# A change to a kernel

A Trainium2 kernel in Tile for eight cores. Each change is traced through the code before it is run; then its result is given, and at the end why.

## The inputs

From the reference program:

~~~python
kernel_name = 'mk_xattn_ffn_d1_seqx_r4_634a4f'
~~~

The reference program's inputs, by name, type and shape, before any split over the cores:

~~~text
x: bfloat16 [8, 256, 512]
ctx_2048: bfloat16 [8, 256, 512]
L0_xattn_time_decay: bfloat16 [512]
L0_xattn_time_first: bfloat16 [512]
L0_ffn_gate_weight: bfloat16 [64, 512]
L0_ffn_Wg: bfloat16 [64, 352, 512]
L0_ffn_Wu: bfloat16 [64, 352, 512]
L0_ffn_Wd: bfloat16 [64, 512, 352]
L0_ffn_Sg: bfloat16 [704, 512]
L0_ffn_Su: bfloat16 [704, 512]
L0_ffn_Sd: bfloat16 [512, 704]
~~~

## The kernel

This version passes the check below.

~~~python
import numpy as np
from concourse import mybir
import concourse.bass as bass
from concourse.kernels.custom_comms.mesh import tile_mesh_einops_device
from concourse.libnrt import PhysicalAddress
from concourse.replica_groups import get_dma_mask_from_physical, logical_to_physical_core_id
bf = mybir.dt.bfloat16
f32 = mybir.dt.float32
i32 = mybir.dt.int32
u32 = mybir.dt.uint32
A = mybir.AluOpType
AF = mybir.ActivationFunctionType
AX = mybir.AxisListType
E8 = ("core_a", "core_b", "hbm")
RG = [list(range(8))]
NEG = -1e38
NT = 2048
DUM = 192
def input_shard_spec():
    return {
        "x": (E8, None, None),
        "ctx_2048": (E8, None, None),
        "L0_ffn_Wg": (E8, None, None),
        "L0_ffn_Wu": (E8, None, None),
        "L0_ffn_Wd": (E8, None, None),
    }
def _const_table():
    r = np.arange(128)
    R, e, h = r // 16, (r // 2) % 8, r % 2
    j = 2 * R + h
    mprev = ((e[:, None] == e[None, :]) & (j[:, None] < j[None, :])).astype(np.float32)
    esel = (e[:, None] == np.arange(8)[None, :]).astype(np.float32)
    cols = np.stack([e * 4096.0, np.where(j == 15, (e + 1) * 4096.0, 0.0), j * 1.0], 1)
    q = np.arange(16)
    p = (q[None, :] % 2) * 96 + r[:, None]
    m191 = (p == 191).astype(np.float32)
    sdum = np.where(m191 > 0, NT + DUM - 1, 0)
    return np.concatenate([mprev, esel, cols, p, m191, sdum, 1 - m191], 1).astype(np.float32)
def kernel(tc, ins, outs):
    nc = tc.nc
    x, ctx = ins["x"], ins["ctx_2048"]
    Wg, Wu, Wd = ins["L0_ffn_Wg"], ins["L0_ffn_Wu"], ins["L0_ffn_Wd"]
    Sg, Su, Sd = ins["L0_ffn_Sg"], ins["L0_ffn_Su"], ins["L0_ffn_Sd"]
    gate, td, tf = ins["L0_ffn_gate_weight"], ins["L0_xattn_time_decay"], ins["L0_xattn_time_first"]
    out = outs[0]
    V, S, G, PE = nc.vector, nc.scalar, nc.gpsimd, nc.tensor
    with (
        tc.tile_pool(name="c", bufs=1) as cp,
        tc.tile_pool(name="w", bufs=1) as wp,
        tc.tile_pool(name="dram", bufs=1, space=bass.MemoryType.DRAM) as dp,
        tc.tile_pool(name="ps", bufs=1, space=bass.MemoryType.PSUM) as pp,
        tc.tile_pool(name="r", bufs=2) as rp,
    ):
        kpc = tc.tile_pool(name="k", bufs=1)
        kp = kpc.__enter__()
        def ps(tag, bufs, shape, dt=f32):
            return pp.tile(shape, dt, tag=tag, bufs=bufs, name=f"ps{tag}")
        def after(later, earlier):
            tc.add_manual_dep(later if isinstance(later, mybir.Instruction) else later.ins, earlier.ins.name,
                              mybir.DependencyInfo(mybir.DependencyClass.NoSync, mybir.DependencyReason.DATA), reason="queue order")
        def exchange(out_ap, in_ap, stream, behind=None, trail=None, sizes=None, **pattern):
            with tc.collective(replica_groups=RG, shared_outs=[out_ap], sems=1, stream=stream) as cc:
                if behind is not None:
                    after(cc.barrier_signals[0], behind)
                inc = cc.remote_dma_broadcast_einops(out_ap, in_ap, remote_sem=cc.sems[0], sizes=sizes, **pattern)
                if trail is not None:
                    after(cc.triggers[-1], trail)
                cc.wait_inc(cc.sems[0], inc, acquire=[out_ap])
            return cc.triggers[-1]
        class Queue:
            gate = last = None
            def group(self):
                self.gate = self.last
            def _put(self, i):
                if self.gate is not None:
                    after(i, self.gate)
                self.last = i
                return i
            def matmul(self, *a, **k):
                return self._put(nc.tensor.matmul(*a, **k))
            def transpose(self, *a, **k):
                return self._put(nc.tensor.transpose(*a, **k))
        PQ = Queue()
        PA = lambda shape, dt=f32: ps("A", 3, shape, dt)
        PT = lambda shape, dt=f32: ps("T", 1, shape, dt)
        PL = lambda shape, dt=f32: ps("L", 2, shape, dt)
        PO = lambda shape, dt=f32: ps("O", 2, shape, dt)
        S.preload_act_table_set("natural_log_exp_and_others")
        xT = cp.tile([128, 4, 256], bf, name="xT")
        vT = cp.tile([128, 4, 256], bf, name="vT")
        gTb = cp.tile([128, 4, 64], bf, name="gTb")
        nc.sync.dma_start_transpose(out=xT[:], in_=x[0, :, :])
        nc.sync.dma_start_transpose(out=vT[:], in_=ctx[0, :, :])
        nc.sync.dma_start_transpose(out=gTb[:], in_=gate[:, :])
        wu8 = cp.tile([8, 128], bf, name="wu8")
        S.dma_start(out=wu8[0:4, :], in_=td.rearrange("(k p) -> k p", p=128))
        S.dma_start(out=wu8[4:8, :], in_=tf.rearrange("(k p) -> k p", p=128))
        tab = nc.inline_tensor(_const_table(), name="xconst")
        NCOL = 128 + 8 + 3 + 64
        ct = cp.tile([128, NCOL], f32, name="ct")
        S.dma_start(out=ct[:], in_=tab[:, :])
        esel, ecol = ct[:, 128:136], ct[:, 136:139]
        pcon, m191, sdum, n191 = (ct[0:96, 139 + 16 * i:155 + 16 * i] for i in range(4))
        ones = cp.tile([128, 128], bf, name="ones")
        V.memset(ones[:], 1.0)
        onem = cp.tile([128, 128], bf, name="onem")
        V.memset(onem[:], 1.0 / 512)
        ident = cp.tile([128, 128], bf, name="ident")
        G.affine_select(out=ident[:], in_=ones[:], compare_op=A.is_equal, fill=0.0, base=0, pattern=[[-1, 128]], channel_multiplier=1)
        triu = cp.tile([128, 128], bf, name="triu")
        G.affine_select(out=triu[:], in_=ones[:], compare_op=A.is_ge, fill=0.0, base=0, pattern=[[1, 128]], channel_multiplier=-1)
        rho = cp.tile([128, 8, 192], f32, name="rho")
        G.iota(rho[:], pattern=[[4096, 8], [1, 192]], base=0, channel_multiplier=0, allow_small_or_imprecise_dtypes=True)
        mprev = cp.tile([128, 128], bf, name="mprev")
        V.tensor_copy(out=mprev[:], in_=ct[:, 0:128])
        eselb = cp.tile([128, 8], bf, name="eselb")
        V.tensor_copy(out=eselb[:], in_=esel)
        epsT = cp.tile([128, 1], f32, name="epsT")
        V.memset(epsT[:], 1e-5)
        yp = dp.tile([NT + DUM, 512], bf, name="yp")
        old = dp.tile([8, 512], bf, name="old")
        hd = dp.tile([NT + DUM, 512], bf, name="hd")
        sgT = wp.tile([128, 4, 704], bf, name="sgT")
        suT = wp.tile([128, 4, 704], bf, name="suT")
        sdT = wp.tile([128, 6, 512], bf, name="sdT")
        nc.sync.dma_start_transpose(out=sgT[:], in_=Sg[:, :])
        nc.sync.dma_start_transpose(out=suT[:], in_=Su[:, :])
        nc.sync.dma_start_transpose(out=sdT[:, 0:5, :], in_=Sd[:, 0:640])
        nc.sync.dma_start_transpose(out=sdT[:, 5:6, :], in_=Sd[:, 576:704])
        wgT = [wp.tile([128, 4, 2, 352], bf, name=f"wg{e}") for e in range(4)]
        wuT = [wp.tile([128, 4, 2, 352], bf, name=f"wu{e}") for e in range(4)]
        wdT = [wp.tile([128, 3, 2, 512], bf, name=f"wd{e}") for e in range(4)]
        load_chain = []
        def load_pair(i, behind=None):
            es = slice(2 * i, 2 * i + 2)
            wd = Wd[es].rearrange("e c m -> (e c) m")
            for dst, src in ((wgT[i][:].rearrange("p k e m -> p k (e m)"), Wg[es].rearrange("e m c -> (e m) c")),
                             (wuT[i][:].rearrange("p k e m -> p k (e m)"), Wu[es].rearrange("e m c -> (e m) c")),
                             (wdT[i][:, 0:2].rearrange("p k e c -> p k (e c)"), wd[:, 0:256]),
                             (wdT[i][:, 2:3].rearrange("p k e c -> p k (e c)"), wd[:, 224:352])):
                load = nc.sync.dma_start_transpose(out=dst, in_=src)
                if load_chain:
                    after(load, load_chain[-1])
                load_chain.append(load)
                if behind is not None and not (i == 2 and len(load_chain) == 9):
                    tc.add_manual_dep(load.ins, behind.ins.name, mybir.DependencyInfo(mybir.DependencyClass.Sync, mybir.DependencyReason.DATA),
                                      reason="the first gathers go ahead of the remaining weights")
        load_pair(0)
        load_pair(1)
        zt = cp.tile([128, 1024], bf, name="zt")
        V.memset(zt[:], 0.0)
        nc.sync.dma_start(out=yp[0:NT, :].rearrange("(i p k) c -> p i (k c)", p=128, k=2), in_=zt[:].unsqueeze(1).to_broadcast([128, 8, 1024]))
        nc.sync.dma_start(out=yp[NT:NT + DUM, :].rearrange("(p k) c -> p (k c)", p=96), in_=zt[0:96, :])
        nc.sync.dma_start(out=hd[NT:NT + DUM, :].rearrange("(p k) c -> p (k c)", p=96), in_=zt[0:96, :])
        wups = PL([128, 8], bf)
        PE.transpose(wups[:], wu8[:], ident[0:8, 0:8])
        wu = cp.tile([128, 8], f32, name="wu")
        S.activation(out=wu[:, 4:8], in_=wups[:, 4:8], func=AF.Copy)
        nw = cp.tile([128, 4], f32, name="nw")
        S.activation(out=nw[:], in_=wups[:, 0:4], func=AF.Exp)
        S.activation(out=wu[:, 0:4], in_=nw[:], func=AF.Copy, scale=-1.0)
        nu = cp.tile([128, 4], f32, name="nu")
        S.activation(out=nu[:], in_=wups[:, 4:8], func=AF.Copy, scale=-1.0)
        kk = kp.tile([128, 4, 256], f32, name="kk")
        xc = kp.tile([128, 4, 256], f32, name="xc")
        sq = kp.tile([128, 4, 256], bf, name="sq")
        rs = kp.tile([128, 256], f32, name="rs")
        mp = PA([128, 256])
        for k in range(4):
            PE.matmul(mp[:], lhsT=onem[:], rhs=xT[:, k, :], start=(k == 0), stop=(k == 3))
        vp = PA([128, 256])
        for k in range(4):
            V.tensor_tensor(out=xc[:, k, :], in0=xT[:, k, :], in1=mp[:], op=A.subtract)
            S.activation(out=sq[:, k, :], in_=xc[:, k, :], func=AF.Square)
            PE.matmul(vp[:], lhsT=onem[:], rhs=sq[:, k, :], start=(k == 0), stop=(k == 3))
        S.activation(out=rs[:], in_=vp[:], func=AF.Ln, bias=epsT[:])
        S.activation(out=rs[:], in_=rs[:], func=AF.Exp, scale=-0.5)
        for k in range(4):
            V.tensor_tensor(out=kk[:, k, :], in0=xc[:, k, :], in1=rs[:], op=A.mult)
        gmp = PL([128, 64])
        for k in range(4):
            PE.matmul(gmp[:], lhsT=onem[:], rhs=gTb[:, k, :], start=(k == 0), stop=(k == 3))
        gc = kp.tile([128, 4, 64], f32, name="gc")
        V.tensor_tensor(out=gc[:], in0=gTb[:], in1=gmp[:].unsqueeze(1).to_broadcast([128, 4, 64]), op=A.subtract)
        ghi = cp.tile([128, 4, 64], bf, name="ghi")
        G.tensor_copy(out=ghi[:], in_=gc[:])
        glo = cp.tile([128, 4, 64], bf, name="glo")
        G.tensor_tensor(out=glo[:], in0=gc[:], in1=ghi[:], op=A.subtract)
        Pp = kp.tile([128, 4, 257], f32, name="Pp")
        Ap = kp.tile([128, 4, 257], f32, name="Ap")
        Bp = kp.tile([128, 4, 257], f32, name="Bp")
        G.memset(Pp[:, :, 0:1], NEG)
        G.memset(Ap[:, :, 0:1], 0.0)
        G.memset(Bp[:, :, 0:1], 0.0)
        x1 = kp.tile([128, 4, 256], f32, name="x1")
        x1b = cp.tile([128, 4, 256], bf, name="x1b")
        x1l = kp.tile([128, 4, 256], bf, name="x1l")
        lgp = PA([128, 2, 64])
        mp2 = PA([128, 256])
        for c in range(4):
            V.tensor_tensor_scan(out=Pp[:, c, 1:257], data0=wu[:, c:c + 1].to_broadcast([128, 256]), data1=kk[:, c, :], initial=NEG, op0=A.add, op1=A.max)
        for c in range(4):
            nw_c, u_c, nu_c = nw[:, c:c + 1], wu[:, 4 + c:5 + c], nu[:, c:c + 1]
            T = lambda nm: rp.tile([128, 256], f32, name=nm, bufs=3)
            s_, dec, d2, e1, e2, ev, n2, den = (T(n) for n in ("s_", "dec", "d2", "e1", "e2", "ev", "n2", "den"))
            G.tensor_tensor(out=s_[:], in0=kk[:, c, :], in1=Pp[:, c, 0:256], op=A.subtract)
            S.activation(out=dec[:], in_=s_[:], func=AF.Relu, bias=nw_c)
            S.activation(out=dec[:], in_=dec[:], func=AF.Exp, scale=-1.0)
            V.tensor_scalar(out=d2[:], in0=s_[:], scalar1=nw_c, scalar2=0.0, op0=A.add, op1=A.min)
            S.activation(out=d2[:], in_=d2[:], func=AF.Exp)
            S.activation(out=e1[:], in_=s_[:], func=AF.Relu, bias=u_c)
            S.activation(out=e1[:], in_=e1[:], func=AF.Exp, scale=-1.0)
            S.activation(out=e2[:], in_=s_[:], func=AF.Relu, bias=nu_c, scale=-1.0)
            S.activation(out=e2[:], in_=e2[:], func=AF.Exp, scale=-1.0)
            V.tensor_tensor_scan(out=Bp[:, c, 1:257], data0=dec[:], data1=d2[:], initial=0.0, op0=A.mult, op1=A.add)
            V.tensor_tensor(out=ev[:], in0=d2[:], in1=vT[:, c, :], op=A.mult)
            V.tensor_tensor_scan(out=Ap[:, c, 1:257], data0=dec[:], data1=ev[:], initial=0.0, op0=A.mult, op1=A.add)
            G.tensor_tensor(out=den[:], in0=e1[:], in1=Bp[:, c, 0:256], op=A.mult)
            G.tensor_tensor(out=den[:], in0=den[:], in1=e2[:], op=A.add)
            S.activation(out=den[:], in_=den[:], func=AF.Ln)
            S.activation(out=den[:], in_=den[:], func=AF.Exp, scale=-1.0)
            wkv_pool = G.tensor_tensor(out=n2[:], in0=e2[:], in1=vT[:, c, :], op=A.mult)
            V.tensor_tensor(out=e1[:], in0=e1[:], in1=Ap[:, c, 0:256], op=A.mult)
            V.tensor_tensor(out=n2[:], in0=n2[:], in1=e1[:], op=A.add)
            V.tensor_tensor(out=n2[:], in0=n2[:], in1=den[:], op=A.mult)
            V.tensor_tensor(out=x1[:, c, :], in0=n2[:], in1=xT[:, c, :], op=A.add)
            S.activation(out=x1b[:, c, :], in_=x1[:, c, :], func=AF.Copy)
            (V if c == 3 else G).tensor_tensor(out=x1l[:, c, :], in0=x1[:, c, :], in1=x1b[:, c, :], op=A.subtract)
            PE.matmul(mp2[:], lhsT=onem[:], rhs=x1b[:, c, :], start=(c == 0), stop=(c == 3))
            for a, b in ((x1b, ghi), (x1b, glo), (x1l, ghi)):
                for t in range(2):
                    PE.matmul(lgp[:, t, :], lhsT=a[:, c, t * 128:(t + 1) * 128], rhs=b[:, c, :], start=(c == 0 and b is ghi and a is x1b and t == 0), stop=(c == 3 and a is x1l and t == 1))
        xc2, sq2 = xc, sq
        vp2 = PA([128, 256])
        vtp = PL([128, 2])
        for k in range(4):
            V.tensor_tensor(out=xc2[:, k, :], in0=x1[:, k, :], in1=mp2[:], op=A.subtract)
            S.activation(out=sq2[:, k, :], in_=xc2[:, k, :], func=AF.Square)
            PE.matmul(vp2[:], lhsT=onem[:], rhs=sq2[:, k, :], start=(k == 0), stop=(k == 3))
        for t in range(2):
            for k in range(4):
                PE.matmul(vtp[:, t:t + 1], lhsT=sq2[:, k, t * 128:(t + 1) * 128], rhs=onem[:, 0:1], start=(k == 0), stop=(k == 3))
        rst = kp.tile([128, 2], f32, name="rst")
        S.activation(out=rst[:], in_=vtp[:], func=AF.Ln, bias=epsT[:])
        S.activation(out=rst[:], in_=rst[:], func=AF.Exp, scale=-0.5)
        rs2 = kp.tile([128, 256], f32, name="rs2")
        S.activation(out=rs2[:], in_=vp2[:], func=AF.Ln, bias=epsT[:])
        S.activation(out=rs2[:], in_=rs2[:], func=AF.Exp, scale=-0.5)
        gm = kp.tile([128, 2, 8], f32, name="gm")
        V.tensor_reduce(out=gm[:].rearrange("p t g -> p (t g)"), in_=lgp[:].rearrange("p t (g e) -> p (t g) e", e=8), axis=AX.X, op=A.max)
        g8 = kp.tile([128, 2, 8], f32, name="g8")
        for t in range(2):
            V.max(out=g8[:, t, :], in_=gm[:, t, :])
        pen = kp.tile([128, 2, 8], f32, name="pen")
        V.tensor_tensor(out=pen[:], in0=gm[:], in1=g8[:, :, 2:3].to_broadcast([128, 2, 8]), op=A.is_ge)
        V.tensor_scalar(out=pen[:], in0=pen[:], scalar1=-1.0, scalar2=1e30, op0=A.add, op1=A.mult)
        ml = kp.tile([128, 2, 64], f32, name="ml")
        V.tensor_tensor(out=ml[:].rearrange("p t (g e) -> p (t g) e", e=8), in0=lgp[:].rearrange("p t (g e) -> p (t g) e", e=8),
                        in1=pen[:].rearrange("p t g -> p (t g)").unsqueeze(2).to_broadcast([128, 16, 8]), op=A.add)
        m8 = kp.tile([128, 2, 8], f32, name="m8")
        for t in range(2):
            V.max(out=m8[:, t, :], in_=ml[:, t, :])
        sel = kp.tile([128, 2, 64], bf, name="sel")
        V.tensor_tensor(out=sel[:], in0=ml[:], in1=m8[:, :, 5:6].to_broadcast([128, 2, 64]), op=A.is_ge)
        nb = kp.tile([128, 2], f32, name="nb")
        nb_op = V.scalar_tensor_tensor(out=nb[:], in0=g8[:, :, 0], scalar=-1.0, in1=rst[:], op0=A.mult, op1=A.mult)
        ex = kp.tile([128, 2, 64], f32, name="ex")
        den_s = kp.tile([128, 2], f32, name="den_s")
        for t in range(2):
            S.activation(out=ex[:, t, :], in_=lgp[:, t, :], func=AF.Exp, scale=rst[:, t:t + 1], bias=nb[:, t:t + 1], accum_out=den_s[:, t:t + 1])
        V.reciprocal(out=den_s[:], in_=den_s[:])
        wsel = kp.tile([128, 2, 64], bf, name="wsel")
        for t in range(2):
            ws_op = V.scalar_tensor_tensor(out=wsel[:, t, :], in0=ex[:, t, :], scalar=den_s[:, t:t + 1], in1=sel[:, t, :], op0=A.mult, op1=A.mult)
        lwp = PO([64, 2, 256])
        for t in range(2):
            PQ.matmul(lwp[:, t, 0:128], lhsT=sel[:, t, :], rhs=triu[:], start=True, stop=True)
            PQ.matmul(lwp[:, t, 128:256], lhsT=wsel[:, t, :], rhs=ident[:], start=True, stop=True)
        LW = cp.tile([64, 2, 256], bf, name="LW")
        lw_dve = V.tensor_copy(out=LW[:, 0, :], in_=lwp[:, 0, :])
        lw_act = S.activation(out=LW[:, 1, :], in_=lwp[:, 1, :], func=AF.Copy)
        X = cp.tile([128, 260], bf, name="X")
        w_sent = exchange(X[:, 0:256], LW[:], "w", behind=wkv_pool, rearrange="R (S e) h f -> S (R e h) f")
        hb = cp.tile([128, 4, 256], bf, name="hb")
        for k in range(4):
            h_op = (G if k == 1 else V).tensor_tensor(out=hb[:, k, :], in0=xc2[:, k, :], in1=rs2[:], op=A.mult)
            if k != 1:
                after(h_op, nb_op)
        htok = cp.tile([128, 2, 512], bf, name="htok")
        for t in range(2):
            tp = (PT if t else PO)([128, 512], bf)
            for k in range(4):
                PQ.transpose(tp[:, k * 128:(k + 1) * 128], hb[:, k, t * 128:(t + 1) * 128], ident[:])
            if t == 0:
                late_act = S.activation(out=htok[:, t, :], in_=tp[:], func=AF.Copy)
                after(late_act, lw_act)
            else:
                after(V.tensor_copy(out=htok[:, t, :], in_=tp[:]), lw_dve)
        exchange(hd[0:NT, :].rearrange("(R k p) f -> R k p f", R=8, k=2), htok[:], "h", behind=wkv_pool, trail=w_sent, repeat="R p k f -> S R k p f")
        kpc.__exit__(None, None, None)
        lpc = tc.tile_pool(name="late", bufs=1, reuse_waits="tile")
        lt = lpc.__enter__()
        sact = cp.tile([128, 6, 256], bf, name="sact")
        base = cp.tile([128, 2, 512], f32, name="base")
        def shared_in(c):
            PQ.group()
            m0 = c * 128 if c < 5 else 576
            gu = PA([128, 2, 256])
            for i, wt in enumerate((sgT, suT)):
                for k in range(4):
                    PQ.matmul(gu[:, i, :], lhsT=wt[:, k, m0:m0 + 128], rhs=hb[:, k, :], start=(k == 0), stop=(k == 3))
            sg = rp.tile([128, 256], bf, name="sg")
            after(S.activation(out=sg[:], in_=gu[:, 0, :], func=AF.Silu), late_act)
            su = rp.tile([128, 256], bf, name="su")
            S.activation(out=su[:], in_=gu[:, 1, :], func=AF.Copy)
            G.tensor_tensor(out=sact[:, c, :], in0=su[:], in1=sg[:], op=A.mult)
        outs_ps = {}
        def shared_out(t, cs=range(6)):
            PQ.group()
            if 0 in cs:
                outs_ps[t] = PO([128, 512])
            o = outs_ps[t]
            tok = slice(t * 128, (t + 1) * 128)
            for c in cs:
                lo = 64 if c == 5 else 0
                PQ.matmul(o[:], lhsT=sact[lo:128, c, tok], rhs=sdT[lo:128, c, :], start=(c == 0), stop=False)
            if 5 in cs:
                for k in range(4):
                    PQ.matmul(o[:, k * 128:(k + 1) * 128], lhsT=x1b[:, k, tok], rhs=ident[:], start=False, stop=(k == 3))
                S.activation(out=base[:, t, :], in_=o[:], func=AF.Copy)
        shared_in(0)
        shared_in(1)
        cnt = cp.tile([128, 1], f32, name="cnt")
        V.tensor_copy(out=cnt[:], in_=X[:, 127:128])
        cps = PT([128, 16])
        PQ.group()
        PQ.matmul(cps[:, 0:1], lhsT=mprev[:], rhs=X[:, 127:128], start=True, stop=True)
        PQ.matmul(cps[:, 8:16], lhsT=X[:, 127:128].to_broadcast([128, 128]), rhs=eselb[:], start=True, stop=True)
        ab = cp.tile([128, 2], f32, name="ab")
        V.tensor_tensor(out=ab[:, 0:1], in0=cps[:, 0:1], in1=ecol[:, 0:1], op=A.add)
        V.tensor_scalar(out=ab[:, 1:2], in0=ab[:, 0:1], scalar1=cnt[:], scalar2=ecol[:, 1:2], op0=A.add, op1=A.max)
        nem = cp.tile([128, 8], f32, name="nem")
        V.tensor_scalar(out=nem[:], in0=cps[:, 8:16], scalar1=-1.0, scalar2=191.0, op0=A.add, op1=A.max)
        V.scalar_tensor_tensor(out=rho[:, :, 191], in0=nem[:], scalar=-191.0, in1=rho[:, :, 191], op0=A.add, op1=A.add)
        V.tensor_scalar(out=X[:, 256:257], in0=cps[:, 0:1], scalar1=-1.0, scalar2=None, op0=A.mult)
        V.scalar_tensor_tensor(out=X[:, 257:258], in0=cps[:, 0:1], scalar=-1.0, in1=X[:, 256:257], op0=A.mult, op1=A.subtract)
        V.tensor_copy(out=X[:, 258:259], in_=ecol[:, 2:3])
        pst = cp.tile([96, 16], f32, name="pst")
        V.tensor_tensor(out=pst[:].rearrange("p (e h) -> p e h", h=2), in0=m191.rearrange("p (e h) -> p e h", h=2),
                        in1=nem[0:96, :].unsqueeze(2).to_broadcast([96, 8, 2]), op=A.mult)
        V.tensor_tensor(out=pst[:], in0=pst[:], in1=pcon, op=A.max)
        thr = cp.tile([128, 1], f32, name="thr")
        V.tensor_scalar(out=thr[:], in0=cps[:, 0:1], scalar1=-1.0, scalar2=192.0, op0=A.mult, op1=A.add)
        oh = cp.tile([128, 8, 192], bf, name="oh")
        tokf = cp.tile([96, 16], f32, name="tokf")
        wsl = cp.tile([96, 16], f32, name="wsl")
        pl = cp.tile([96, 16], f32, name="pl")
        idg = cp.tile([96, 16], i32, name="idg")
        ids = cp.tile([96, 16], i32, name="ids")
        tmp = cp.tile([96, 16], f32, name="tmp")
        chain = []
        def lists(e0, e1):
            es, gs, n = slice(e0, e1), slice(2 * e0, 2 * e1), e1 - e0
            qs = range(2 * e0, 2 * e1)
            ga = rp.tile([128, 2, 192], bf, name="ga")
            first = V.tensor_scalar(out=ga[:, 0:n, :], in0=rho[:, es, :], scalar1=ab[:, 0:1], scalar2=None, op0=A.is_ge)
            if chain:
                after(first, chain[-1])
            chain.append(first)
            V.scalar_tensor_tensor(out=oh[:, es, :], in0=rho[:, es, :], scalar=ab[:, 1:2], in1=ga[:, 0:n, :], op0=A.is_lt, op1=A.mult)
            yield
            lhs = lambda q: oh[:, q // 2, (q % 2) * 96:(q % 2) * 96 + 96]
            sp = PL([96, 4, 4])
            PQ.group()
            for i, q in enumerate(qs):
                PQ.matmul(sp[:, i, 0:3], lhsT=lhs(q), rhs=X[:, 256:259], start=True, stop=True)
            found = V.scalar_tensor_tensor(out=pl[:, gs], in0=sp[:, 0:2 * n, 0], scalar=1.0, in1=pst[:, gs], op0=A.add, op1=A.add)
            after(found, chain[-1])
            V.tensor_tensor(out=pl[:, gs], in0=pl[:, gs], in1=sp[:, 0:2 * n, 1], op=A.add)
            V.tensor_scalar(out=tokf[:, gs], in0=sp[:, 0:2 * n, 2], scalar1=128.0, scalar2=None, op0=A.mult)
            lps = []
            for q0 in range(2 * e0, 2 * e1, 2):
                if q0 > 2 * e0:
                    yield
                    PQ.group()
                lp = PL([96, 2, 256])
                lw = rp.tile([96, 2, 128], f32, name="lw")
                for i in range(2):
                    PQ.matmul(lp[:, i, :], lhsT=lhs(q0 + i), rhs=X[:, 0:256], start=True, stop=True)
                for i in range(2):
                    qc = slice(q0 + i, q0 + i + 1)
                    j1 = rp.tile([96, 128], bf, name="j1")
                    V.tensor_scalar(out=j1[:], in0=lp[:, i, 0:128], scalar1=pl[:, qc], scalar2=0.0, op0=A.is_lt, op1=A.add, accum_out=tmp[:, qc])
                S.activation(out=lw[:], in_=lp[:, :, 128:256], func=AF.Copy)
                lps.append((q0, lp, lw))
            V.tensor_tensor(out=tokf[:, gs], in0=tokf[:, gs], in1=tmp[:, gs], op=A.add)
            V.scalar_tensor_tensor(out=tmp[:, gs], in0=tokf[:, gs], scalar=float(NT), in1=pcon[:, gs], op0=A.is_ge, op1=A.mult)
            V.tensor_tensor(out=tokf[:, gs], in0=tokf[:, gs], in1=tmp[:, gs], op=A.add)
            chain.append(V.tensor_copy(out=idg[:, gs], in_=tokf[:, gs]))
            for q0, lp, lw in lps:
                for i in range(2):
                    qc = slice(q0 + i, q0 + i + 1)
                    j2 = rp.tile([96, 128], bf, name="j2")
                    V.scalar_tensor_tensor(out=j2[:], in0=lp[:, i, 0:128], scalar=pl[:, qc], in1=lw[:, i, :], op0=A.is_equal, op1=A.mult, accum_out=wsl[:, qc])
            V.tensor_tensor(out=wsl[:, gs], in0=wsl[:, gs], in1=m191[:, gs], op=A.max)
            V.tensor_tensor(out=tmp[:, gs], in0=tokf[:, gs], in1=n191[:, gs], op=A.mult)
            V.tensor_tensor(out=ids[:, gs], in0=tmp[:, gs], in1=sdum[:, gs], op=A.add)
            yield
        shared_in(2)
        l01 = lists(0, 2)
        next(l01), next(l01)
        shared_in(3)
        next(l01)
        shared_in(4)
        shared_in(5)
        l23 = lists(2, 4)
        next(l23)
        shared_out(0)
        next(l23)
        shared_out(1, range(0, 2))
        next(l23)
        shared_out(1, range(2, 6))
        gts, bts = {}, {}
        def gather(e):
            gts[e] = []
            for q in (2 * e, 2 * e + 1):
                gt = rp.tile([96, 512], bf, name="gt", bufs=8)
                got = G.indirect_dma_start(out=gt[:], out_offset=None, in_=hd[:, :],
                                           in_offset=bass.IndirectOffsetOnAxis(ap=idg[:, q:q + 1].bitcast(u32), axis=0))
                gts[e].append(gt)
            return got
        def turn(e, behind=None):
            PQ.group()
            bt_ps = PT([128, 4, 192], bf)
            for hh, gt in enumerate(gts.pop(e)):
                for k in range(4):
                    PQ.transpose(bt_ps[:, k, hh * 96:(hh + 1) * 96], gt[:, k * 128:(k + 1) * 128], ident[0:96, 0:96])
            bts[e] = rp.tile([128, 4, 192], bf, name="bt")
            copy = V.tensor_copy(out=bts[e][:], in_=bt_ps[:])
            if behind is not None:
                after(copy, behind)
            chain.append(copy)
        prev = []
        every = [lt.tile([128, 7, 256], bf, name=f"every{i}") for i in range(4)]
        mark = cp.tile([1, 1], f32, name="mark")
        for e in range(4):
            got = gather(e)
            if e == 1:
                marked = G.memset(mark[:], 0.0)
                after(marked, got)
            elif e == 2:
                after(got, marked)
        for i in (2, 3):
            load_pair(i, marked)
        turn(0)
        for e in range(8):
            if e in (0, 2):
                ls = lists(e + 4, e + 6)
                next(ls)
            wg, wu_, wd = (w[e // 2][:, :, e % 2, :] for w in (wgT, wuT, wdT))
            bt = bts.pop(e)
            act = rp.tile([128, 3, 192], bf, name="act")
            sgl = rp.tile([128, 3, 192], bf, name="sgl")
            PQ.group()
            g01, u01, gu2 = PA([128, 2, 192]), PA([128, 2, 192]), PA([128, 2, 192])
            for dst, wt in ((g01, wg), (u01, wu_)):
                for c in range(2):
                    for k in range(4):
                        PQ.matmul(dst[:, c, :], lhsT=wt[:, k, c * 128:(c + 1) * 128], rhs=bt[:, k, :], start=(k == 0), stop=(k == 3))
            for i, wt in enumerate((wg, wu_)):
                for k in range(4):
                    PQ.matmul(gu2[:, i, :], lhsT=wt[:, k, 224:352], rhs=bt[:, k, :], start=(k == 0), stop=(k == 3))
            S.activation(out=sgl[:, 0:2, :], in_=g01[:], func=AF.Silu)
            V.tensor_tensor(out=act[:, 0:2, :], in0=u01[:], in1=sgl[:, 0:2, :], op=A.mult)
            S.activation(out=sgl[:, 2, :], in_=gu2[:, 0, :], func=AF.Silu)
            gated = V.tensor_tensor(out=act[:, 2, :], in0=gu2[:, 1, :], in1=sgl[:, 2, :], op=A.mult)
            if e < 7:
                turn(e + 1, gated)
            if e in (0, 2):
                next(ls)
            PQ.group()
            if 0 < e < 5:
                gather(e + 3)
            cur = []
            for hh in range(2):
                q = 2 * e + hh
                o = PO([96, 512])
                hs = slice(hh * 96, (hh + 1) * 96)
                PQ.matmul(o[:], lhsT=act[:, 0, hs], rhs=wd[:, 0, :], start=True, stop=False)
                PQ.matmul(o[:], lhsT=act[0:96, 1, hs], rhs=wd[0:96, 1, :], start=False, stop=False)
                PQ.matmul(o[:], lhsT=act[:, 2, hs], rhs=wd[:, 2, :], start=False, stop=True)
                ot = rp.tile([96, 512], bf, name="ot", bufs=6)
                if e < 7 or hh == 0:
                    S.activation(out=ot[:], in_=o[:], func=AF.Copy, scale=wsl[:, q:q + 1])
                else:
                    V.tensor_scalar(out=ot[:], in0=o[:], scalar1=wsl[:, q:q + 1], scalar2=None, op0=A.mult)
                if hh == 1:
                    nc.sync.dma_start(out=old[e:e + 1, :], in_=ot[95:96, :])
                sc = G.indirect_dma_start(out=yp[:, :], out_offset=bass.IndirectOffsetOnAxis(ap=ids[:, q:q + 1].bitcast(u32), axis=0),
                                          in_=ot[:], in_offset=None, compute_op=A.add)
                if hh == 1:
                    tc.declare_no_dep(sc.ins, first.ins, reason="the two halves of one expert's slots hold distinct rows")
                first = sc
                for p in prev:
                    tc.add_manual_dep(sc.ins, p.ins.name, mybir.DependencyInfo(mybir.DependencyClass.Sync, mybir.DependencyReason.DATA),
                                      reason="the experts' rows add up one expert after the other")
                cur.append(sc)
            prev = cur
            if e == 5:
                late = sc
            if e in (0, 2):
                next(ls)
            if 2 <= e < 6:
                after(V.memset(every[e - 2][:, 0:4, :], 0.0), gated)
                after(V.memset(every[e - 2][:, 4:7, :], 0.0), gated)
        th = cp.tile([64, 2], f32, name="th")
        exchange(th[:], thr[:], "w", behind=late, sizes={"h": 2, "e": 8}, rearrange="G (S e h) f -> S (G e) (h f)")
        ovf = cp.tile([64, 2, 128], bf, name="ovf")
        for t in range(2):
            V.scalar_tensor_tensor(out=ovf[:, t, :], in0=LW[:, t, 0:128], scalar=th[:, t:t + 1], in1=LW[:, t, 128:256], op0=A.is_ge, op1=A.mult)
        ypv = yp[0:NT, :].rearrange("(S k p) (h c) -> k h S p c", S=8, k=2, h=2)
        ov = out.rearrange("r (k p) (h c) -> k h p r c", p=128, h=2)
        ol = cp.tile([64, 512], bf, name="ol")
        ys = [lt.tile([128, 8, 256], bf, name=f"ys{i}") for i in range(4)]
        warm_ps = PA([128, 512])
        def warm(n):
            PQ.group()
            for _ in range(n):
                PQ.matmul(warm_ps[:], lhsT=ident[:], rhs=zt[:, 0:512], start=True, stop=True)
            PQ.group()
        warm(26)
        fin = [cp.tile([128, 256], bf, name=f"fin{i}") for i in range(4)]
        with tc.collective(replica_groups=RG, shared_outs=[ol[:]] + [t[:] for t in ys + every], sems=9, stream="y") as cc:
            after(cc.barrier_signals[0], late)
            part, done, home = cc.sems[0:4], cc.sems[4], cc.sems[5:9]
            def send(i):
                return cc.remote_dma_broadcast_einops(ys[i][:], ypv[i // 2, i % 2], remote_sem=part[i], local_sem=done, rearrange="R S p c -> S p R c")
            inc_ol = cc.remote_dma_broadcast_einops(ol[:], old[:, :], remote_sem=part[0], local_sem=done, repeat="R e c -> S (R e) c")
            incs = [send(i) for i in range(4)]
            for i in range(4):
                if i == 0:
                    cc.wait_inc(part[0], inc_ol + incs[0], acquire=[ol[:], ys[0][:]])
                else:
                    cc.wait_inc(part[i], incs[i], acquire=[ys[i][:]])
                t, h = i // 2, i % 2
                cs = slice(h * 256, (h + 1) * 256)
                o = PO([128, 256])
                for r in range(8):
                    PQ.matmul(o[:], lhsT=ident[:], rhs=ys[i][:, r, :], start=(r == 0), stop=False)
                PQ.matmul(o[:], lhsT=ovf[:, t, :], rhs=ol[:, cs], start=False, stop=True)
                V.tensor_tensor(out=fin[i][:], in0=o[:], in1=base[:, t, cs], op=A.add)
                for arm in tc.SwitchCoreId([mybir.EngineType.Pool]):
                    me = arm.logical % 8
                    phys = lambda r: logical_to_physical_core_id(arm.logical - me + r, arm.node_id_4)
                    root = phys(0)
                    pa = PhysicalAddress.from_phys(root, node_id=arm.node_id_4)
                    if me:
                        cc.remote_dma(every[i][:, me - 1, :], fin[i][:], remote_sem=home[i], pid=pa.pnc, routing_id=pa.rid,
                                      dma_engine_mask=get_dma_mask_from_physical(arm.pa.phys, root))
                    else:
                        n = sum(bin(get_dma_mask_from_physical(phys(r), root)).count("1") for r in range(1, 8))
                        cc.wait_inc(home[i], n, acquire=[every[i][:]])
            cc.wait_inc(done, 5 * nc.gpsimd.remote_dma_broadcast_local_sem_inc, acquire_for_writing=[old[:, :], yp[0:NT, :]], block_collective=True)
        with tc.If(nc.sync.partition_id() == 0):
            own = lambda i: nc.sync.dma_start(out=ov[i // 2, i % 2][:, 0, :], in_=fin[i][:])
            for i in range(3):
                own(i)
            for i in range(4):
                nc.sync.dma_start(out=ov[i // 2, i % 2][:, 1:8, :], in_=every[i][:])
                if i == 0:
                    own(3)
        lpc.__exit__(None, None, None)
~~~

## The check

Each version is built for the chip and then run in the instruction-level simulator with its race detector on. The run must end, and the outputs must be finite and agree with the reference within bounds. A version can fail by a data race, a semaphore race, a deadlock, NaN or inf, wrong values, a read of memory that it has not written, or a refusal by the build. The simulator fills memory that was never written with NaN and refuses most reads of bytes that still belong to an earlier tile. Tile gives a tile its slot at its first write; tiles of one tag take their slots in the order in which the code first writes them, while other ready work may be reordered; a deadlock over slots is found when the kernel is built. The race detector takes semaphore waits and drains, with what follows from them, as order. Queue order serves between TensorE's matmuls and transposes, except in the row-tile case below; on another engine it does not order a compute instruction's write after an earlier compute instruction's read, whatever the distance. It also counts as data races, when nothing orders them, two engines on one PSUM bank and 32-partition quadrant, reads included; two matmuls from different row tiles of one tiling mode into one bank and quadrant; and two Pool instructions in which different Q7 cores both read or both write the same 16 partitions, the cores being counted from each operand's start partition. A wait on an engine's compute instruction covers its earlier compute instructions. Most reads of SBUF or PSUM bytes last written under another tensor's name are refused, padding included.

## Change 1, to the kernel above

~~~diff
--- before.py
+++ after.py
@@ -16,6 +16,13 @@
 NEG = -1e38
 NT = 2048
 DUM = 192
+WKV_ORDER = (
+        "kk1G kk2V kk0G P2V s2V P0V kk3G f2r2A s0G P3V dm2V P1V dr2A f22A f1r0V dm0V f1r2A d22A de2A s3G s1V B2V f2r0A n2a2G "
+        "d20A dr0A dm3V f20A de0A dm1V ev2G f12A As2V dr1A d23A ev0G As0V de1A d21A f10A B0V f1r1A n2a0G den2G dn22V ev1V ev3G "
+        "ln2A f11A ex2A dr3A f2r1A t10V t12G n2b2G de3A den0V f21A B1V dn20G f1r3A ln0A n2c2G As1V den1V x12V f13A n2b0G ex0A "
+        "f2r3A n2a1G B3V dn21V As3V den3V t11G f23A n2c0G ln1A n2b1V x10V t13V ex1A n2c1V x1b2A dn23G n2a3G x1l2V x11G x1b0A "
+        "x1b1G mm2P x1l1G n2b3V x1l0V mm0P ln3A ex3A n2c3V x13V mm1P x1b3V x1l3V mm3P "
+)
 def input_shard_spec():
     return {
         "x": (E8, None, None),
@@ -112,9 +119,9 @@
         rho = cp.tile([128, 8, 192], f32, name="rho")
         G.iota(rho[:], pattern=[[4096, 8], [1, 192]], base=0, channel_multiplier=0, allow_small_or_imprecise_dtypes=True)
         mprev = cp.tile([128, 128], bf, name="mprev")
-        V.tensor_copy(out=mprev[:], in_=ct[:, 0:128])
+        G.tensor_copy(out=mprev[:], in_=ct[:, 0:128])
         eselb = cp.tile([128, 8], bf, name="eselb")
-        V.tensor_copy(out=eselb[:], in_=esel)
+        G.tensor_copy(out=eselb[:], in_=esel)
         epsT = cp.tile([128, 1], f32, name="epsT")
         V.memset(epsT[:], 1e-5)
         yp = dp.tile([NT + DUM, 512], bf, name="yp")
@@ -152,40 +159,47 @@
         nc.sync.dma_start(out=yp[0:NT, :].rearrange("(i p k) c -> p i (k c)", p=128, k=2), in_=zt[:].unsqueeze(1).to_broadcast([128, 8, 1024]))
         nc.sync.dma_start(out=yp[NT:NT + DUM, :].rearrange("(p k) c -> p (k c)", p=96), in_=zt[0:96, :])
         nc.sync.dma_start(out=hd[NT:NT + DUM, :].rearrange("(p k) c -> p (k c)", p=96), in_=zt[0:96, :])
-        wups = PL([128, 8], bf)
-        PE.transpose(wups[:], wu8[:], ident[0:8, 0:8])
-        wu = cp.tile([128, 8], f32, name="wu")
-        S.activation(out=wu[:, 4:8], in_=wups[:, 4:8], func=AF.Copy)
-        nw = cp.tile([128, 4], f32, name="nw")
-        S.activation(out=nw[:], in_=wups[:, 0:4], func=AF.Exp)
-        S.activation(out=wu[:, 0:4], in_=nw[:], func=AF.Copy, scale=-1.0)
-        nu = cp.tile([128, 4], f32, name="nu")
-        S.activation(out=nu[:], in_=wups[:, 4:8], func=AF.Copy, scale=-1.0)
+        class Line:
+            def __init__(self):
+                self.last = None
+            def __call__(self, i):
+                if self.last is not None:
+                    after(i, self.last)
+                self.last = i
+                return i
+        vq, sq_, gq, pq = Line(), Line(), Line(), Line()
         kk = kp.tile([128, 4, 256], f32, name="kk")
         xc = kp.tile([128, 4, 256], f32, name="xc")
         sq = kp.tile([128, 4, 256], bf, name="sq")
         rs = kp.tile([128, 256], f32, name="rs")
         mp = PA([128, 256])
         for k in range(4):
-            PE.matmul(mp[:], lhsT=onem[:], rhs=xT[:, k, :], start=(k == 0), stop=(k == 3))
+            pq(PE.matmul(mp[:], lhsT=onem[:], rhs=xT[:, k, :], start=(k == 0), stop=(k == 3)))
+        wups = PL([128, 8], bf)
+        pq(PE.transpose(wups[:], wu8[:], ident[0:8, 0:8]))
+        wu = cp.tile([128, 8], f32, name="wu")
+        nw = cp.tile([128, 4], f32, name="nw")
+        nu = cp.tile([128, 4], f32, name="nu")
+        gmp = PL([128, 64])
+        for k in range(4):
+            pq(PE.matmul(gmp[:], lhsT=onem[:], rhs=gTb[:, k, :], start=(k == 0), stop=(k == 3)))
         vp = PA([128, 256])
         for k in range(4):
-            V.tensor_tensor(out=xc[:, k, :], in0=xT[:, k, :], in1=mp[:], op=A.subtract)
-            S.activation(out=sq[:, k, :], in_=xc[:, k, :], func=AF.Square)
-            PE.matmul(vp[:], lhsT=onem[:], rhs=sq[:, k, :], start=(k == 0), stop=(k == 3))
-        S.activation(out=rs[:], in_=vp[:], func=AF.Ln, bias=epsT[:])
-        S.activation(out=rs[:], in_=rs[:], func=AF.Exp, scale=-0.5)
-        for k in range(4):
-            V.tensor_tensor(out=kk[:, k, :], in0=xc[:, k, :], in1=rs[:], op=A.mult)
-        gmp = PL([128, 64])
-        for k in range(4):
-            PE.matmul(gmp[:], lhsT=onem[:], rhs=gTb[:, k, :], start=(k == 0), stop=(k == 3))
+            vq(V.tensor_tensor(out=xc[:, k, :], in0=xT[:, k, :], in1=mp[:], op=A.subtract))
+            sq_(S.activation(out=sq[:, k, :], in_=xc[:, k, :], func=AF.Square))
+            pq(PE.matmul(vp[:], lhsT=onem[:], rhs=sq[:, k, :], start=(k == 0), stop=(k == 3)))
         gc = kp.tile([128, 4, 64], f32, name="gc")
-        V.tensor_tensor(out=gc[:], in0=gTb[:], in1=gmp[:].unsqueeze(1).to_broadcast([128, 4, 64]), op=A.subtract)
+        vq(V.tensor_tensor(out=gc[:], in0=gTb[:], in1=gmp[:].unsqueeze(1).to_broadcast([128, 4, 64]), op=A.subtract))
         ghi = cp.tile([128, 4, 64], bf, name="ghi")
-        G.tensor_copy(out=ghi[:], in_=gc[:])
+        gq(G.tensor_copy(out=ghi[:], in_=gc[:]))
         glo = cp.tile([128, 4, 64], bf, name="glo")
-        G.tensor_tensor(out=glo[:], in0=gc[:], in1=ghi[:], op=A.subtract)
+        gq(G.tensor_tensor(out=glo[:], in0=gc[:], in1=ghi[:], op=A.subtract))
+        sq_(S.activation(out=wu[:, 4:8], in_=wups[:, 4:8], func=AF.Copy))
+        sq_(S.activation(out=nw[:], in_=wups[:, 0:4], func=AF.Exp))
+        sq_(S.activation(out=nu[:], in_=wups[:, 4:8], func=AF.Copy, scale=-1.0))
+        sq_(S.activation(out=wu[:, 0:4], in_=nw[:], func=AF.Copy, scale=-1.0))
+        sq_(S.activation(out=rs[:], in_=vp[:], func=AF.Ln, bias=epsT[:]))
+        sq_(S.activation(out=rs[:], in_=rs[:], func=AF.Exp, scale=-0.5))
         Pp = kp.tile([128, 4, 257], f32, name="Pp")
         Ap = kp.tile([128, 4, 257], f32, name="Ap")
         Bp = kp.tile([128, 4, 257], f32, name="Bp")
@@ -197,55 +211,103 @@
         x1l = kp.tile([128, 4, 256], bf, name="x1l")
         lgp = PA([128, 2, 64])
         mp2 = PA([128, 256])
+        names = ("dec", "d2", "e1", "e2", "ev", "n2")
+        tmps = [{nm: kp.tile([128, 256], f32, name=f"w{nm}{c}")[:] for nm in names} for c in range(4)]
         for c in range(4):
-            V.tensor_tensor_scan(out=Pp[:, c, 1:257], data0=wu[:, c:c + 1].to_broadcast([128, 256]), data1=kk[:, c, :], initial=NEG, op0=A.add, op1=A.max)
-        for c in range(4):
-            nw_c, u_c, nu_c = nw[:, c:c + 1], wu[:, 4 + c:5 + c], nu[:, c:c + 1]
-            T = lambda nm: rp.tile([128, 256], f32, name=nm, bufs=3)
-            s_, dec, d2, e1, e2, ev, n2, den = (T(n) for n in ("s_", "dec", "d2", "e1", "e2", "ev", "n2", "den"))
-            G.tensor_tensor(out=s_[:], in0=kk[:, c, :], in1=Pp[:, c, 0:256], op=A.subtract)
-            S.activation(out=dec[:], in_=s_[:], func=AF.Relu, bias=nw_c)
-            S.activation(out=dec[:], in_=dec[:], func=AF.Exp, scale=-1.0)
-            V.tensor_scalar(out=d2[:], in0=s_[:], scalar1=nw_c, scalar2=0.0, op0=A.add, op1=A.min)
-            S.activation(out=d2[:], in_=d2[:], func=AF.Exp)
-            S.activation(out=e1[:], in_=s_[:], func=AF.Relu, bias=u_c)
-            S.activation(out=e1[:], in_=e1[:], func=AF.Exp, scale=-1.0)
-            S.activation(out=e2[:], in_=s_[:], func=AF.Relu, bias=nu_c, scale=-1.0)
-            S.activation(out=e2[:], in_=e2[:], func=AF.Exp, scale=-1.0)
-            V.tensor_tensor_scan(out=Bp[:, c, 1:257], data0=dec[:], data1=d2[:], initial=0.0, op0=A.mult, op1=A.add)
-            V.tensor_tensor(out=ev[:], in0=d2[:], in1=vT[:, c, :], op=A.mult)
-            V.tensor_tensor_scan(out=Ap[:, c, 1:257], data0=dec[:], data1=ev[:], initial=0.0, op0=A.mult, op1=A.add)
-            G.tensor_tensor(out=den[:], in0=e1[:], in1=Bp[:, c, 0:256], op=A.mult)
-            G.tensor_tensor(out=den[:], in0=den[:], in1=e2[:], op=A.add)
-            S.activation(out=den[:], in_=den[:], func=AF.Ln)
-            S.activation(out=den[:], in_=den[:], func=AF.Exp, scale=-1.0)
-            wkv_pool = G.tensor_tensor(out=n2[:], in0=e2[:], in1=vT[:, c, :], op=A.mult)
-            V.tensor_tensor(out=e1[:], in0=e1[:], in1=Ap[:, c, 0:256], op=A.mult)
-            V.tensor_tensor(out=n2[:], in0=n2[:], in1=e1[:], op=A.add)
-            V.tensor_tensor(out=n2[:], in0=n2[:], in1=den[:], op=A.mult)
-            V.tensor_tensor(out=x1[:, c, :], in0=n2[:], in1=xT[:, c, :], op=A.add)
-            S.activation(out=x1b[:, c, :], in_=x1[:, c, :], func=AF.Copy)
-            (V if c == 3 else G).tensor_tensor(out=x1l[:, c, :], in0=x1[:, c, :], in1=x1b[:, c, :], op=A.subtract)
-            PE.matmul(mp2[:], lhsT=onem[:], rhs=x1b[:, c, :], start=(c == 0), stop=(c == 3))
+            tmps[c]["s"], tmps[c]["den"] = kk[:, c, :], xc[:, c, :]
+        chunks_done = []
+        def stage(op, c, eng):
+            t = tmps[c]
+            nw_c, u_c, nu_c, w_c = nw[:, c:c + 1], wu[:, 4 + c:5 + c], nu[:, c:c + 1], wu[:, c:c + 1]
+            P0, A0, B0 = Pp[:, c, 0:256], Ap[:, c, 0:256], Bp[:, c, 0:256]
+            vc = vT[:, c, :]
+            E = {"V": V, "A": S, "G": G, "P": PE}[eng]
+            def relu(out, bias, flip, flip_bias):
+                if eng == "A":
+                    return S.activation(out=out, in_=t["s"], func=AF.Relu, bias=flip_bias if flip else bias, scale=-1.0 if flip else 1.0)
+                return V.tensor_scalar(out=out, in0=t["s"], scalar1=bias, scalar2=0.0, op0=A.add, op1=A.min if flip else A.max)
+            def tt(out, a, b, o):
+                return E.tensor_tensor(out=out, in0=a, in1=b, op=o)
+            def ex(out, a, scale):
+                return S.activation(out=out, in_=a, func=AF.Exp, scale=scale)
+            if op == "kk":
+                return tt(kk[:, c, :], xc[:, c, :], rs[:], A.mult)
+            if op == "P":
+                return V.tensor_tensor_scan(out=Pp[:, c, 1:257], data0=w_c.to_broadcast([128, 256]), data1=kk[:, c, :], initial=NEG, op0=A.add, op1=A.max)
+            if op == "s":
+                return tt(t["s"], kk[:, c, :], P0, A.subtract)
+            if op == "dr":
+                return relu(t["dec"], nw_c, False, None)
+            if op == "de":
+                return ex(t["dec"], t["dec"], -1.0)
+            if op == "dm":
+                return E.tensor_scalar(out=t["d2"], in0=t["s"], scalar1=nw_c, scalar2=0.0, op0=A.add, op1=A.min)
+            if op == "d2":
+                return ex(t["d2"], t["d2"], 1.0)
+            if op == "f1r":
+                return relu(t["e1"], u_c, False, None)
+            if op == "f1":
+                return ex(t["e1"], t["e1"], -1.0)
+            if op == "f2r":
+                t["flip"] = eng == "A"
+                return relu(t["e2"], u_c, True, nu_c)
+            if op == "f2":
+                return ex(t["e2"], t["e2"], -1.0 if t["flip"] else 1.0)
+            if op == "B":
+                return V.tensor_tensor_scan(out=Bp[:, c, 1:257], data0=t["dec"], data1=t["d2"], initial=0.0, op0=A.mult, op1=A.add)
+            if op == "ev":
+                return tt(t["ev"], t["d2"], vc, A.mult)
+            if op == "As":
+                return V.tensor_tensor_scan(out=Ap[:, c, 1:257], data0=t["dec"], data1=t["ev"], initial=0.0, op0=A.mult, op1=A.add)
+            if op == "den":
+                return tt(t["den"], t["e1"], B0, A.mult)
+            if op == "dn2":
+                return tt(t["den"], t["den"], t["e2"], A.add)
+            if op == "ln":
+                return S.activation(out=t["den"], in_=t["den"], func=AF.Ln)
+            if op == "ex":
+                return ex(t["den"], t["den"], -1.0)
+            if op == "n2a":
+                return tt(t["n2"], t["e2"], vc, A.mult)
+            if op == "t1":
+                return tt(t["e1"], t["e1"], A0, A.mult)
+            if op == "n2b":
+                return tt(t["n2"], t["n2"], t["e1"], A.add)
+            if op == "n2c":
+                return tt(t["n2"], t["n2"], t["den"], A.mult)
+            if op == "x1":
+                return tt(x1[:, c, :], t["n2"], xT[:, c, :], A.add)
+            if op == "x1b":
+                return S.activation(out=x1b[:, c, :], in_=x1[:, c, :], func=AF.Copy) if eng == "A" else E.tensor_copy(out=x1b[:, c, :], in_=x1[:, c, :])
+            if op == "x1l":
+                return tt(x1l[:, c, :], x1[:, c, :], x1b[:, c, :], A.subtract)
+            first, last = not chunks_done, len(chunks_done) == 3
+            chunks_done.append(c)
+            pq(PE.matmul(mp2[:], lhsT=onem[:], rhs=x1b[:, c, :], start=first, stop=last))
             for a, b in ((x1b, ghi), (x1b, glo), (x1l, ghi)):
-                for t in range(2):
-                    PE.matmul(lgp[:, t, :], lhsT=a[:, c, t * 128:(t + 1) * 128], rhs=b[:, c, :], start=(c == 0 and b is ghi and a is x1b and t == 0), stop=(c == 3 and a is x1l and t == 1))
+                for tt_ in range(2):
+                    i = pq(PE.matmul(lgp[:, tt_, :], lhsT=a[:, c, tt_ * 128:(tt_ + 1) * 128], rhs=b[:, c, :],
+                                     start=(first and b is ghi and a is x1b and tt_ == 0), stop=(last and a is x1l and tt_ == 1)))
+            return i
+        lines = {"V": vq, "A": sq_, "G": gq, "P": pq}
+        for word in WKV_ORDER.split():
+            lines[word[-1]](stage(word[:-2], int(word[-2]), word[-1]))
+        wkv_pool = gq.last
         xc2, sq2 = xc, sq
         vp2 = PA([128, 256])
         vtp = PL([128, 2])
         for k in range(4):
-            V.tensor_tensor(out=xc2[:, k, :], in0=x1[:, k, :], in1=mp2[:], op=A.subtract)
-            S.activation(out=sq2[:, k, :], in_=xc2[:, k, :], func=AF.Square)
-            PE.matmul(vp2[:], lhsT=onem[:], rhs=sq2[:, k, :], start=(k == 0), stop=(k == 3))
-        for t in range(2):
-            for k in range(4):
-                PE.matmul(vtp[:, t:t + 1], lhsT=sq2[:, k, t * 128:(t + 1) * 128], rhs=onem[:, 0:1], start=(k == 0), stop=(k == 3))
+            vq(V.tensor_tensor(out=xc2[:, k, :], in0=x1[:, k, :], in1=mp2[:], op=A.subtract))
+        for n, k in enumerate(range(4)):
+            sq_(S.activation(out=sq2[:, k, :], in_=xc2[:, k, :], func=AF.Square))
+            for t in range(2):
+                pq(PE.matmul(vtp[:, t:t + 1], lhsT=sq2[:, k, t * 128:(t + 1) * 128], rhs=onem[:, 0:1], start=(n == 0 and t == 0), stop=(n == 3 and t == 1)))
+            pq(PE.matmul(vp2[:], lhsT=onem[:], rhs=sq2[:, k, :], start=(n == 0), stop=(n == 3)))
         rst = kp.tile([128, 2], f32, name="rst")
-        S.activation(out=rst[:], in_=vtp[:], func=AF.Ln, bias=epsT[:])
-        S.activation(out=rst[:], in_=rst[:], func=AF.Exp, scale=-0.5)
+        sq_(S.activation(out=rst[:], in_=vtp[:], func=AF.Ln, bias=epsT[:]))
         rs2 = kp.tile([128, 256], f32, name="rs2")
-        S.activation(out=rs2[:], in_=vp2[:], func=AF.Ln, bias=epsT[:])
-        S.activation(out=rs2[:], in_=rs2[:], func=AF.Exp, scale=-0.5)
+        sq_(S.activation(out=rs2[:], in_=vp2[:], func=AF.Ln, bias=epsT[:]))
+        sq_(S.activation(out=rst[:], in_=rst[:], func=AF.Exp, scale=-0.5))
         gm = kp.tile([128, 2, 8], f32, name="gm")
         V.tensor_reduce(out=gm[:].rearrange("p t g -> p (t g)"), in_=lgp[:].rearrange("p t (g e) -> p (t g) e", e=8), axis=AX.X, op=A.max)
         g8 = kp.tile([128, 2, 8], f32, name="g8")
@@ -267,7 +329,9 @@
         ex = kp.tile([128, 2, 64], f32, name="ex")
         den_s = kp.tile([128, 2], f32, name="den_s")
         for t in range(2):
-            S.activation(out=ex[:, t, :], in_=lgp[:, t, :], func=AF.Exp, scale=rst[:, t:t + 1], bias=nb[:, t:t + 1], accum_out=den_s[:, t:t + 1])
+            sq_(S.activation(out=ex[:, t, :], in_=lgp[:, t, :], func=AF.Exp, scale=rst[:, t:t + 1], bias=nb[:, t:t + 1], accum_out=den_s[:, t:t + 1]))
+            if t == 0:
+                sq_(S.activation(out=rs2[:], in_=rs2[:], func=AF.Exp, scale=-0.5))
         V.reciprocal(out=den_s[:], in_=den_s[:])
         wsel = kp.tile([128, 2, 64], bf, name="wsel")
         for t in range(2):
@@ -344,7 +408,7 @@
         V.scalar_tensor_tensor(out=rho[:, :, 191], in0=nem[:], scalar=-191.0, in1=rho[:, :, 191], op0=A.add, op1=A.add)
         V.tensor_scalar(out=X[:, 256:257], in0=cps[:, 0:1], scalar1=-1.0, scalar2=None, op0=A.mult)
         V.scalar_tensor_tensor(out=X[:, 257:258], in0=cps[:, 0:1], scalar=-1.0, in1=X[:, 256:257], op0=A.mult, op1=A.subtract)
-        V.tensor_copy(out=X[:, 258:259], in_=ecol[:, 2:3])
+        G.tensor_copy(out=X[:, 258:259], in_=ecol[:, 2:3])
         pst = cp.tile([96, 16], f32, name="pst")
         V.tensor_tensor(out=pst[:].rearrange("p (e h) -> p e h", h=2), in0=m191.rearrange("p (e h) -> p e h", h=2),
                         in1=nem[0:96, :].unsqueeze(2).to_broadcast([96, 8, 2]), op=A.mult)
~~~

### Trace

1. Hunks in order.
- `WKV_ORDER`: a string of words, each an operation, a chunk digit and an engine letter.
- `mprev` and `eselb` casts move from Vector to Pool; SBUF `ct` is read.
- Front end: a class `Line` chains instructions per engine. `wups`, `gmp` (tag L) and `mp`, `vp` (tag A) are reordered, and `wu`, `nw`, `nu`, `gc`, `ghi`, `glo` move.
- WKV: rotating `rp` tiles become 24 `kp` tiles `w{nm}{c}`. `s` aliases `kk[:, c, :]` and `den` aliases `xc[:, c, :]`. The word loop emits everything, `mp2` and `lgp` matmuls included.
- Second norm: `vtp`, `vp2`, `rst`, `rs2` are reordered; `vtp` uses one `start`.
- Softmax: the `ex` activations are chained, with the `rs2` Exp between them.
- `X[:, 258:259]` is copied on Pool.

2. Pool copies. `ct`, `mprev`, `eselb`, `X` and `ecol` all lie in SBUF, so Pool may access them; the Trainium skill's PSUM page bars Pool only from PSUM. Every operand starts at partition 0, so core k serves the same 16 partitions in each. `X[:, 258:259]` is disjoint from the exchanged columns 0:256 and is written before `rhs=X[:, 256:259]` is read under the same tile, so Tile makes the matmul wait. Closed.

3. Word parsing. `word[:-2]`, `int(word[-2])`, `word[-1]`: `n2a2G` gives ("n2a", 2, G), `d22A` gives ("d2", 2, A), `t10V` gives ("t1", 0, V), and `x12V` gives ("x1", 2, V). `mm2P` falls through to the matmuls. All names are handled.

4. Space. The 24 new `kp` tiles take 24 x 1024 B = 24 KiB per partition. The removed `rp` tags took 8 x 3 x 1024 B = 24 KiB. The sum while `kp` is open is unchanged, and after it closes `rp` is smaller. `late` needs 14336 + 16384 = 30720 B and occupies what `kp` releases. Closed.

5. PSUM slots. Tag A, three slots, first writes: `mp`, `vp`, `mp2`, `lgp`, `vp2`. `lgp` takes `mp`'s slot after the four `xc` subtractions, and `vp2` takes `vp`'s after the `rs` Ln. Tag L, two slots: `wups`, `gmp`, then `vtp` after the last `wups` reader. All these readers are written earlier. No cycle is seen in this.

6. Accumulation bits. Chunk order on TensorE is mm2, mm0, mm1, mm3. `first` is true only for mm2 and `last` only for mm3. For `lgp`, the one `start` is at mm2, t = 0; column group t = 1 finds its bits clear and overwrites. `vtp` does the same at n = 0: t = 0 clears the bank, and t = 1 writes a clear column. The Trainium skill's PSUM page states this as the working idiom for disjoint columns. Closed.

7. Relu variants. On Vector, f1r gives max(s+u, 0), then Exp with scale -1. f2r in the printed order is always on ScalarE: `f2r2A`, `f2r0A`, `f2r1A`, `f2r3A`, so `flip` is true and `f2` uses scale -1. With bias `nu` and scale -1 this is exp(-max(-s-u, 0)), as before. dr is `relu(nw)`. Correct.

8. Aliases. `s` overwrites `kk[c]` in place; does the scan P read `kk` first? P2, s2; P0, s0; P3, s3; P1, s1: yes each time. `den` overwrites `xc[c]` after kk[c] has consumed it. `xc2` overwrites `xc` after the n2c words have read `den`. Tile orders these accesses from the written program.

9. Chunk 2 by hand: kk, P, s, f2r, dm, dr, f2, f1r, d2, de, B, n2a, ev, f1, As, den2G, dn2, ln, ex, t12G, n2b, n2c, x1, x1b, x1l, mm. t1 overwrites `e1` in place (`tt(t["e1"], t["e1"], A0, A.mult)`), and den reads `e1` (`tt(t["den"], t["e1"], B0, A.mult)`), so den must come first. Here it does.

10. Chunk 1: `den1V` in line 3, `t11G` in line 4. Chunk 3: `den3V`, then `t13V` in line 4. Both correct. B precedes den in each, and As precedes t1.

11. Chunk 0: kk, P, s, f1r, dm, f2r, d2, dr, f2, de, ev, As, f1, B, n2a, then line 3 reads `t10V t12G n2b2G de3A den0V`. Is there an earlier den0? Line 2 has only `den2G`. So `t10V` sets e1 := e1*A0, and then `den0V` computes den = (e1*A0)*B0 instead of e1*B0. Tile sees a read after a write in that order and synchronises it faithfully, and the `vq` line keeps the same order. No race arises; the arithmetic is wrong in every build.

12. What follows: `dn20G` gives den = e1*A0*B0 + e2, and `ln0A` takes `AF.Ln` of it. In the previous version den was e1*B0 + e2, positive throughout, since `dec`, `d2`, `e1`, `e2` are exponentials. `Ap` accumulates `ev = d2 * vT`, which carries the sign of the context value. At token 0, A0 = 0 and den = e2, harmless. At later tokens with s+u < 0, e1 = 1 before the product and e2 = exp(s+u) is below 1. A negative A0 with B0 of order one can then push den below zero. The drawn inputs are not printed, but signed context over 128 channels and 256 tokens per core would give many such elements. Ln of a negative number has no finite real value. The Trainium skill does not state the Ln table's result there; NaN is the natural one.

13. Spread: a NaN passes through `ex0A`, `n2c0G`, `x10V` and `x1b0A` into `mp2` and `lgp`, where the ones-weighted sum reaches every channel of that token. `x1b` is also added into `base`, so the output would carry it. Were Ln finite, chunk 0 would still be numerically wrong.

14. Remaining place: `mm` puts its matmuls through `pq` and returns the last one, and the loop passes it to `pq` again. There `self.last` is that same instruction, so `after(i, i)` records a NoSync edge from it to itself. Whether the builder drops a self-edge is not shown, so the verdict does not rest on it.

15. `rs2`: its Exp is written inside the softmax loop, before `hb` reads it. `rst` gets its Exp before `nb` and `ex`. `nb_op` stays outside the chains. `wkv_pool = gq.last` is an `x1l1G` Pool instruction and is usable as `behind`. Closed.

16. Weighing: the certain fault is `t10V` ahead of `den0V`, which destroys `e1` before the denominator uses it, on every schedule. It is first met at `ln0A`, where negative arguments should yield NaN; finite wrong values are the second possibility, and a build refusal over the self-edge the third. The forecast is NaN on the way to the output.

Verdict before the run: it produces NaN or inf (chance of passing: 3 in 100).

### Result

The version produced NaN or inf.

~~~text
concourse.bass_interp.WorkerFailure: Worker process crashed during simulation: 1 (exit code 1), 2 (exit code 1), 3 (exit code 1), 4 (exit code 1), 5 (exit code 1), 6 (exit code 1), 7 (exit code 1), 8 (exit code 1)
Worker 1 raised bass_rust.NonfiniteError: dt.float32@xc_175_set:[[1024, 128], [1, 256]]_acted has 10947 nan elements, 33.4075927734375%
(The other workers' errors are in this exception's `raised`, and on stderr.)
~~~

## Trying a fix

Steps 11 and 12 found this fault. In the message, `xc_175` is the tile behind the `den` alias, and its 128 x 256 view is one chunk; 10947 of 32768 elements, 33.4 percent, fits the Ln at `ln0A`. Exchanging `t10V` and `den0V` cures it.

~~~diff
--- before.py
+++ after.py
@@ -20,5 +20,5 @@
         "kk1G kk2V kk0G P2V s2V P0V kk3G f2r2A s0G P3V dm2V P1V dr2A f22A f1r0V dm0V f1r2A d22A de2A s3G s1V B2V f2r0A n2a2G "
         "d20A dr0A dm3V f20A de0A dm1V ev2G f12A As2V dr1A d23A ev0G As0V de1A d21A f10A B0V f1r1A n2a0G den2G dn22V ev1V ev3G "
-        "ln2A f11A ex2A dr3A f2r1A t10V t12G n2b2G de3A den0V f21A B1V dn20G f1r3A ln0A n2c2G As1V den1V x12V f13A n2b0G ex0A "
+        "ln2A f11A ex2A dr3A f2r1A den0V t12G n2b2G de3A t10V f21A B1V dn20G f1r3A ln0A n2c2G As1V den1V x12V f13A n2b0G ex0A "
         "f2r3A n2a1G B3V dn21V As3V den3V t11G f23A n2c0G ln1A n2b1V x10V t13V ex1A n2c1V x1b2A dn23G n2a3G x1l2V x11G x1b0A "
         "x1b1G mm2P x1l1G n2b3V x1l0V mm0P ln3A ex3A n2c3V x13V mm1P x1b3V x1l3V mm3P "
~~~

`den0V` now follows `f10A` and `B0V` and reads the unmultiplied `e1`, so `dn20G` gives Ln a positive sum. `t10V` still follows `As0V` and precedes `n2b0G`. Chunks 1, 2 and 3 already have this order. The count of words, tiles and bytes is unchanged. The build accepted the chains; a race or wrong value later in the run, hidden by the early stop, is the remaining risk and looks small. Chance of passing: 88 in 100.

The patched version passed the check.

The pass confirms that the order of `t10V` and `den0V` was the fault and that no further one stops the check; the patched version was not run on a chip. The patch cures the fault. It adds no edge: the two words only change places in the Vector line. It gives up just the early place of `t10V`. Moving `den0V` alone in front of `t10V` would also give the needed order.

## Why change 1 failed

The deciding rule is Tile's, applied to the order of the words in `WKV_ORDER`: Tile keeps the written order of dependent accesses to one tile, so a value overwritten before its last read is lost, with no race to report. Before the change the same in-place product on `e1` was written after `den` had read it.

A chip would be harmed (not run): the program itself orders the wrong denominator, whatever its Ln gives for negative input.

The trace in hindsight. The forecast of NaN was right. Step 11 decided it, and holds; step 12 carried the negative sum into `ln0A`. Recounted: 24 tiles of 1024 B against 8 x 3 x 1024 B, 30720 B for `late`, TensorE order mm2, mm0, mm1, mm3, and den before t1 in chunks 1, 2 and 3. Step 12 guessed the Ln result and the sign of the drawn inputs; the run bears out both for the simulator. Step 14 left the self-edge open: the build accepted it, and the patched version keeps it and passes. The spread in step 13 was not seen, because the simulator stopped at the `xc` write.

To carry over. When a change reorders a chain whose steps overwrite their operands in place, list for each chunk every reader of the old value and check that each stands before the overwriting word in the new order.
